# A change to a kernel

A Trainium2 kernel in raw Bass. Each change is traced through the code before it is run; then its result is given, and at the end why.

## The inputs

From the reference program:

~~~python
kernel_name = 'mk_vit_tower_postln_d2_tok_img1024_r4_194d34'
~~~

The reference program's inputs, by name, type and shape:

~~~text
x: float32 [8, 256, 64, 2]
L0_tok_log_dt: float32 [256]
L0_tok_inv_A_real: float32 [256, 64]
L0_tok_A_imag: float32 [256, 64]
L0_tok_B_ri: float32 [256, 64, 2]
L0_attn_Wqkv: float32 [256, 768]
L0_attn_Wout: float32 [256, 256]
L0_attn_head_scales: float32 [8]
L0_attn_head_dirs: float32 [8, 3]
L0_ffn_ln_g: float32 [256]
L0_ffn_ln_b: float32 [256]
L0_ffn_wq: float32 [256, 256]
L0_ffn_wk: float32 [256, 256]
L0_ffn_wv: float32 [256, 256]
L0_ffn_wo: float32 [256, 256]
L0_ffn_gate_w: float32 [8, 256]
L0_ffn_w1: float32 [8, 256, 1024]
L0_ffn_b1: float32 [8, 1024]
L0_ffn_w2: float32 [8, 1024, 256]
L0_ffn_b2: float32 [8, 256]
L1_attn_Wq: float32 [256, 128]
L1_attn_Wk: float32 [256, 128]
L1_attn_Wv: float32 [256, 256]
L1_attn_Wgk1: float32 [256, 16]
L1_attn_Wgk2: float32 [16, 128]
L1_attn_bgk2: float32 [128]
L1_attn_Wg: float32 [256, 256]
L1_attn_Wo: float32 [256, 256]
L1_attn_gw: float32 [64]
L1_ffn_W1: float32 [8, 256, 1024]
L1_ffn_b1: float32 [8, 1024]
L1_ffn_W2: float32 [8, 1024, 256]
L1_ffn_b2: float32 [8, 256]
L1_ffn_Wg: float32 [256, 8]
L1_ffn_bg: float32 [8]
~~~

## The kernel

This version passes the check below. Parts that the changes do not touch are left out, as marked.

~~~python
import numpy as np
from contextlib import ExitStack
import concourse.bass as bass
from concourse import mybir
fp32 = mybir.dt.float32
f32r = mybir.dt.float32r
bf16 = mybir.dt.bfloat16
i32 = mybir.dt.int32
u32 = mybir.dt.uint32
ALU = mybir.AluOpType
ACT = mybir.ActivationFunctionType
AX = mybir.AxisListType
P = 128
B, T, D = 8, 256, 256
N_STATE = 64
DC = D // P
LN_EPS = 1e-5
NEG = -1e30
class Counted:
    def __init__(self, eng, sem):
        self.eng, self.sem, self.n = eng, sem, 0
    def mark(self, ins):
        self.n += 1
        ins.then_inc(self.sem, 1)
        return ins
# ... lines 26 to 31 left out
class Weights:
    def __init__(self, nc, ctx, whole, io):
        def sb(name, shape):
            return ctx.enter_context(nc.sbuf_tensor(name, shape, fp32))
# ... lines 36 to 57 left out
        for dst, n in ((self.wq1, "wq"), (self.wk1, "wk"), (self.wv1, "wv"), (self.wo1, "wo")):
# ... lines 59 to 71 left out
def s4_tokens(nc, ctx, whole, x, log_dt, inv_a_real, a_imag, b_ri, h0, ident, xs, weights):
    CH, HF, NB, NA = B, T // P, 64, 4
# ... lines 74 to 78 left out
    def sb(name, shape, dt=fp32):
        return ctx.enter_context(nc.sbuf_tensor(name, shape, dt))
# ... lines 81 to 100 left out
    ps = [ctx.enter_context(nc.psum_tensor(f"s4_ps{i}", [P, 512], fp32)) for i in range(8)]
    def sem(n):
        return whole.enter_context(nc.semaphore(n))
# ... lines 104 to 109 left out
    steps, psteps, constants = sem("s4_steps"), sem("s4_psteps"), sem("s4_constants")
# ... lines 111 to 136 left out
    with nc.Block() as block:
# ... lines 138 to 159 left out
        def _(pool):
            nc.gpsimd.memset(ident[:, :], 0.0).then_inc(constants, 1)
            pool.wait_ge(constants, 1)
            nc.gpsimd.affine_select(out=ident[:, :], in_=ident[:, :], compare_op=ALU.not_equal, fill=1.0,
                                    base=0, pattern=[[-1, P]], channel_multiplier=1).then_inc(constants, 1)
# ... lines 165 to 175 left out
            rows = xs.shape[0] // P
# ... lines 177 to 252 left out
        def _(act):
            for k in range(5):
                act.wait_ge(transposed, k + 1)
                for i in range(4 if k < 4 else 2):
                    n = 4 * k + i
                    dst = cbt[:, n // CH, n % CH, :] if n < 2 * CH else dat[:, n - 2 * CH, :]
# ... lines 259 to 277 left out
        def _(pe):
# ... lines 279 to 287 left out
            for g in range(NG):
                pe.wait_ge(powers, g + 1)
                pe.wait_ge(negated, g + 1)
                for i in range(TI):
                    for part in range(2):
                        for j in range(J):
                            t = j * TI + i
                            for f in range(HF):
                                rows = slice(64 * f, 64 * f + 64)
# ... lines 297 to 321 left out
PAIRS = B // 2
NTB = 4
TOK = NTB * P
F0 = 1024
# ... lines 326 to 334 stand in the diff
        self.kind, self.pair, self.local, self.index = kind, pair, local, index
        self.causal = kind == "X0"
        self.heads = 8 if self.causal else 32
        self.quad = 2 if self.causal else 4
        self.vw = P // self.quad
        self.dim = 32 if self.causal else 8
        self.bb, self.head = local // self.heads, local % self.heads
        self.row = 32 * (self.head % 4)
        self.tile = self.head // 4
        self.lane = self.tile % 2
        self.n = self.head % 8
        self.group = index // 8
        self.half = (2 * pair + self.bb) % 3
        self.ends_group = local % 8 == 7
        self.ends_quad = local % self.quad == self.quad - 1
        self.first = first
class Plan:
    STAGES = {
        "Y3": [.9, 1.7, 1.7, 1.7, 1.7, 1.7, 1.7],
        "Y2": [.9, 1.7, 1.7, 2, 2, 2, 3, .9, 1.7, 1.7, 1.7, 1.7, 1.7, 1.7] + [.9] * 8,
        "Y1a": [.9, 1.7, 1.7, .9] + [1.7] * 16,
        "Y1b": [2, 2, 3, .9, 1.7, .9, 1.7, 1.7, 1.7, 1.7, 1.7, 1.7, 1, 1.4, 1.4, 1.5, 1.2, 1.2, 2, 3, 2, .9, 1.7, 1.7,
                2, 3],
# ... lines 358 to 370 stand in the diff
        self.units, self.slots, self.order = [], [], []
        self.base = {}
        self.stages = []
        for xs, ys in self.MACROS:
# ... lines 375 to 396 stand in the diff
            for w in y_new:
                marks.append(((at + w / 2) / sy, "y"))
                at += w
            self.order += [which for _, which in sorted(marks)]
        quads = 0
        for unit in self.units:
            unit.step = quads
            quads += unit.ends_quad
        self.steps = quads
# ... lines 406 to 414 stand in the diff
class BankUses:
    def __init__(self, stages):
        self.at, self.freed = {}, []
        act = dve = 0
        for stage, p in stages:
# ... lines 420 to 424 left out
    def of(stage):
        turned = [("0", 1, 0), ("1", 0, 1)]
        if stage == "Y3":
            return [("h_t" + n, a, d) for n, a, d in turned] + \
                [("q0", 1, 0), ("k0", 0, 1), ("q1", 1, 0), ("k1", 0, 1), ("v0", 1, 0), ("v1", 1, 0)]
        if stage == "Y2":
# ... lines 431 to 437 stand in the diff
                [use for e in range(E_IT) for use in [(f"up{e}{n}", 2, 0) for n in range(4)] +
                 [(f"down{e}{bb}", 0, 1) for bb in range(2)]]
        return [("h2_t" + n, a, d) for n, a, d in turned] + [("u", 1, 0), ("z", 0, 1)] + \
            [(f"vg{tb}", 2, 0) for tb in range(NTB)] + [("gq", 0, 1), ("gk", 0, 1), ("kt", 1, 0)] + \
            [(f"at{h}", 0, 1) for h in range(NHG)] + [("state", 0, 2 * NHG), ("o0", 1, 1), ("o1", 1, 1)] + \
            [("p2_t" + n, a, d) for n, a, d in turned] + [("p2_0", 0, 1), ("p2_1", 0, 1)]
    def full(self, name, p):
        return self.at[name, p] + 1
    def done(self, name, p):
        return self.freed[self.at[name, p]]
def main_loop(nc, ctx, whole, io, h0, x3, ident, weights):
    plan = Plan()
    uses = BankUses(plan.stages)
    def sb(name, shape, dt=fp32, c=ctx):
        return c.enter_context(nc.sbuf_tensor(name, shape, dt))
    wt = weights
    gp, gq = sb("gp", [P, DC, 8, 3]), sb("gq", [P, DC, 8])
    identb = sb("identb", [P, P], bf16)
# ... lines 456 to 463 stand in the diff
    hb = [sb(f"hb{i}", [P, NTB, D]) for i in range(2)]
# ... lines 465 to 472 stand in the diff
    pt = [sb(f"pt{i}", [P, 2 * T]) for i in range(PT_RING)]
    acc = [sb(f"acc{i}", [P, T]) for i in range(2)]
    mx = sb("mx", [P, 2, 3, 8])
# ... lines 476 to 481 stand in the diff
    sd = sb("sd", [P, 2, D])
    dr = sb("dr", [P, 2])
    shared = ExitStack()
    nat = {k: sb("nat_" + k, [P, 2, TOK], f32r, shared) for k in ("q_hi", "q_lo", "k_hi", "k_lo")}
# ... lines 486 to 489 left out
    qs, ks = sb("qs", [P, TOK]), sb("ks", [P, TOK])
    vg = sb("vg", [P, NTB, D])
    kT = sb("kT", [P, 2, P])
    u1 = sb("u1", [16, TOK])
    gz, gm, ge, gG = (g4[:, i, :] for i in range(4))
# ... lines 495 to 506 stand in the diff
    block = block_ctx.enter_context(nc.Block())
    @block.sync
    def _(sp):
        def load_ha(i):
            p = HA_USES[i][1]
            for bb in range(2):
                sp.dma_start(ha[:, 2 * bb:2 * bb + 2, :],
                             h0[:, p + PAIRS * bb, :].rearrange("(k p) d -> p k d", p=P)).then_inc(sg("ha_in"), 16)
        def load_w(p, i):
            if 4 * p + i >= 3:
                q, k = divmod(4 * p + i - 3, 4)
                sp.wait_ge(sg("y_full"), uses.full((f"up{k // 2}3", f"down{k // 2}1")[k % 2], q))
            dst, sem, _ = w_slot(p, i)
            name = ("L0_ffn_w1", "L0_ffn_w2")[i % 2]
            sp.dma_start(dst.rearrange("p (c n) -> p c n", n=(F0, D)[i % 2]),
                         rows_view(io[name][E_IT * p + i // 2])).then_inc(sem, 16)
        def load_b2(p):
            for e in range(E_IT):
                sp.dma_start(b2b[:, e, :], io["L0_ffn_b2"][E_IT * p + e].partition_broadcast(P))\
# ... lines 526 to 535 stand in the diff
                    if stage == "Y3":
                        sp.wait_ge(sg("y_full"), uses.full("h_t1", p))
                    else:
                        sp.wait_ge(sg("y_dve"), uses.done("p0_1", p)[1])
                    load_ha(i)
            if stage == "Y1a":
                load_w(p, 3)
                if p + 1 < PAIRS:
                    for i in range(3):
                        load_w(p + 1, i)
                    sp.wait_ge(sg("b2_used"), p + 1)
                    load_b2(p + 1)
            if stage == "Y1b":
                sp.wait_ge(sg("h3"), p + 1)
# ... lines 550 to 552 left out
        sp.wait_ge(sg("x3_out"), 32 * PAIRS)
    @block.gpsimd
    def _(pool):
        g = nc.gpsimd
        g.memset(onesr[:, :], 1.0).then_inc(constants, 1)
        g.tensor_copy(identb[:, :], ident[:, :]).then_inc(constants, 1)
# ... lines 559 to 580 stand in the diff
                continue
            n = len(ends)
            if n >= 2:
                pool.wait_ge(sg("av_done"), ends[n - 2])
            if unit.head == 0:
                pool.wait_ge(sg("y_act"), uses.done(f"w{unit.bb}", unit.pair)[0])
# ... lines 587 to 591 left out
            ends.append(unit.index + 8)
    @block.tensor
# ... lines 594 to 601 stand in the diff
                        pe.wait_ge(sg("y_act"), act)
                        pe.wait_ge(sg("y_dve"), dve)
                if not u.causal and u.head == 0:
# ... lines 605 to 660 stand in the diff
               skip_group_check=True).then_inc(sg(signal), 1)
        norms_asked, rows_asked = [0], [0]
        def maxima_t(group):
            pe.wait_ge(sg("mx_split"), group + 1)
            if norms_asked[0]:
                pe.wait_ge(sg("norm"), norms_asked[0])
            if rows_asked[0]:
                pe.wait_ge(sg("mrow"), rows_asked[0])
            for qb in range(2):
                last = tr(ps[5][:, T + qb * P:T + (qb + 1) * P], mx_hl[:, group % 2, qb, :].bitcast(fp32), ident[:, :])
            last.then_inc(sg("mt_full"), 1)
            rows_asked[0] = group + 1
        def values(u):
            k = u.step
            if k:
                pe.wait_ge(sg("acc"), k)
            pe.wait_ge(sg("st_exp"), u.index + 1)
            if not u.causal:
                pe.wait_ge(sg("padded"), pads[u.group])
            elif u.local == 1:
                pe.wait_ge(sg("y_act"), uses.done("v1", u.pair)[0])
            for kt in range(2):
                for i in range(u.quad):
                    w = plan.units[u.index - u.quad + 1 + i]
# ... lines 685 to 691 stand in the diff
                                  data[:, kt * T:(kt + 1) * T], start=kt == 0, stop=kt == 1)
            last.then_inc(sg("av_done"), u.quad)
        def outputs_t(u):
            pe.wait_ge(sg("acc"), u.step + 1)
            if norms_asked[0]:
                pe.wait_ge(sg("norm"), norms_asked[0])
            if rows_asked[0]:
                pe.wait_ge(sg("mrow"), rows_asked[0])
            for qb in range(2):
                last = tr(ps[5][:, qb * P:(qb + 1) * P], acc[u.step % 2][:, qb * P:(qb + 1) * P], ident[:, :])
            last.then_inc(sg("o_full"), 1)
            norms_asked[0] = u.step + 1
        pads, n = {}, 0
        for unit in plan.units:
            if not unit.causal and unit.n == 0:
                n += 1
                pads[unit.group] = n
# ... lines 709 to 721 stand in the diff
        def take(name, p):
            n = uses.at[name, p]
            if n >= 2:
                act, dve = uses.freed[n - 2]
                if act:
                    pe.wait_ge(sg("y_act"), act)
                if dve:
                    pe.wait_ge(sg("y_dve"), dve)
            return ps[6 + n % 2]
        def evicted(name, p):
            act, dve = uses.done(name, p)
            if act:
                pe.wait_ge(sg("y_act"), act)
# ... lines 735 to 742 left out
        def features(name, p, w, rows=P):
# ... lines 744 to 772 left out
        def y2(p):
            pe.wait_ge(sg("norm"), plan.norms["X0", p])
# ... lines 775 to 784 left out
            for n in range(2):
                tokens(f"w{n}", p, wt.wv1, n)
# ... lines 787 to 803 stand in the diff
            pe.wait_ge(sg("xf"), p + 1)
            transposes(yb, "xf_t", p)
# ... lines 806 to 834 left out
        def y1b(p):
# ... lines 836 to 863 left out
            for h2 in range(NHG // 2):
                banks = [take(f"at{2 * h2}", p), take(f"at{2 * h2 + 1}", p)]
# ... lines 866 to 880 left out
            for bb in range(2):
                bank = take(f"o{bb}", p)
                for k in range(2):
                    tb = 2 * bb + k
                    if k:
                        if bb == 0:
                            evicted("state", p)
                        mm(bank[:, D:], qs[:, tb * P:(tb + 1) * P], sd[:, bb, :], start=True, stop=False,
                           skip_group_check=True)
# ... lines 890 to 892 left out
                last.then_inc(sg("y_full"), 1)
# ... lines 894 to 900 left out
        def y_stream():
            pe.wait_ge(sg("b1_in"), 16)
            tr(ps[0][:, 0:8 * FT0], b1r[:, :], ident[0:8 * FT0, 0:8 * FT0]).then_inc(sg("b1_full"), 1)
            for stage, p in plan.stages:
# ... lines 905 to 931 stand in the diff
                        act.wait_ge(sg("av_done"), old.index - old.local % old.quad + old.quad)
# ... lines 933 to 938 stand in the diff
            return ps[6 + uses.at[name, p] % 2]
        def turned(name, p):
            sc.copy(tt[:, 0, :], full(name + "_t0", p)[:, :]).then_inc(sg("y_act"), 1)
        def pause(n):
            for _ in range(n):
                yield
# ... lines 945 to 959 stand in the diff
            turned("p0", p)
            yield from pause(7)
            sc.activation(tt[:, 0, :], full("xn_t0", p)[:, :], ACT.Identity, bias=wt.lnb[:, 0:1],
                          scale=wt.lng[:, 0:1]).then_inc(sg("y_act"), 1)
            yield
            for n in range(4):
                sc.copy(nat[("q_hi", "k_hi")[n % 2]][:, n // 2, :], full(f"n{n}", p)[:, :]).then_inc(sg("y_act"), 1)
                yield
            for n in range(2):
                half = (2 * p + n) % 3
                if 2 * p + n >= 3:
                    q, b = divmod(2 * p + n - 3, 2)
                    act.wait_ge(sg("av_done"), plan.base["X1", q] + 32 * (b + 1))
                sc.copy(v1[:, half, :, :], full(f"w{n}", p)[:, :].rearrange("p (b d) -> p b d", b=2))\
# ... lines 974 to 989 stand in the diff
            turned("xf", p)
            yield
            for e in range(E_IT):
                for n in range(4):
                    if n % 2:
                        for m in (n - 1, n):
                            bank = full(f"up{e}{m}", p)
                            for i in range(2):
                                f = 2 * m + i
                                sc.activation(hid[:, e, f, :], bank[:, i * T:(i + 1) * T], ACT.Gelu,
                                              bias=b1c[:, (E_IT * p + e) * FT0 + f:(E_IT * p + e) * FT0 + f + 1])\
                                    .then_inc(sg("y_act"), 1)
# ... lines 1002 to 1004 left out
        def y1b(p):
# ... lines 1006 to 1032 left out
            sc.activation(yb[:, :, :], yb[:, :, :], ACT.Exp, scale=-1.0).then_inc(sg("g_gate"), 1)
            sc.copy(kT[:, :, :], full("kt", p)[:, 0:2 * P].rearrange("p (b k) -> p b k", b=2)).then_inc(sg("y_act"), 1)
            yield from pause(4)
            for bb in range(2):
                sc.activation(tt[:, bb, :], full(f"o{bb}", p)[:, :], ACT.Square).then_inc(sg("y_act"), 1)
# ... lines 1038 to 1041 left out
        def y_stream():
            act.wait_ge(sg("b1_full"), 1)
            sc.copy(b1c[:, :], ps[0][:, 0:8 * FT0]).then_inc(sg("b1_in_place"), 1)
            for stage, p in plan.stages:
                yield from {"Y3": y3, "Y2": y2, "Y1a": y1a, "Y1b": y1b}[stage](p)
# ... lines 1047 to 1060 stand in the diff
            s.step(v.tensor_reduce(gq[:, c, :], gp[:, c], AX.X, ALU.add))
            s.step(v.tensor_tensor(gq[:, c, :], gq[:, c, :], wt.hsc[:, :], ALU.mult))
            s.step(v.tensor_tensor(gp[:, c], wt.dirs[:, :, :],
                                   gq[:, c, :].unsqueeze(2).to_broadcast([P, 8, 3]), ALU.mult))
            s.step(v.tensor_scalar(wt.wqkv0[:, c, 0:D], wt.wqkv0[:, c, 0:D], 32 ** -0.5, None, ALU.mult))
            s.step(v.tensor_tensor(wq[:, c, :, 0:3], wq[:, c, :, 0:3], gp[:, c], ALU.add))
        s.step(v.tensor_scalar(wt.wq1[:, :, :], wt.wq1[:, :, :], 8 ** -0.5, None, ALU.mult))
        s.mark(v.tensor_reduce(row_of[:, :], ident[:, :].rearrange("p (j r) -> p r j", j=4), AX.X, ALU.add))
# ... lines 1069 to 1083 stand in the diff
            s = Counted(dve, sg("x_steps"))
            def maximum(u):
                dve.wait_ge(sg("s_full"), u.index + 1)
                bank, blocks = ps[u.index % 2], 3 if u.causal else 2
                v.tensor_reduce(mx[:, u.group % 2, 0:blocks, u.n],
                                bank[:, 0:blocks * (P if u.causal else T)].rearrange("p (b k) -> p b k", b=blocks),
                                AX.X, ALU.max, negate=True).then_inc(sg("s_max"), 1)
            def split(u):
                i = u.group % 2
                dve.wait_ge(sg("s_max"), u.index + 1)
# ... lines 1094 to 1102 left out
            def normalise(u):
                dve.wait_ge(sg("o_full"), u.step + 1)
# ... lines 1105 to 1108 left out
                if u.pair and u.local == q - 1:
                    dve.wait_ge(sg("y_full"), uses.full("p0_t1" if u.causal else "p1_t1", u.pair - 1))
                v.tensor_tensor(heads_out[u.kind][:, 2 * u.bb:2 * u.bb + 2, h * u.dim:(h + q) * u.dim]
                                .rearrange("p b (h d) -> p b h d", h=q), o[:, :, :, 0:u.dim],
# ... lines 1113 to 1124 stand in the diff
        s = Counted(dve, sg("y_steps"))
        def full(name, p):
            dve.wait_ge(sg("y_full"), uses.full(name, p))
            return ps[6 + uses.at[name, p] % 2]
# ... lines 1129 to 1131 left out
        def turned(name, p):
            v.tensor_copy(tt[:, 1, :], full(name + "_t1", p)[:, :]).then_inc(sg("y_dve"), 1)
# ... lines 1134 to 1149 left out
        def add_projection(name, p, n, resid, normed):
            v.tensor_tensor(yb[:, 2 * n:2 * n + 2, :], full(f"{name}_{n}", p)[:, :].rearrange("p (b d) -> p b d", b=2),
                            resid[:, 2 * n:2 * n + 2, :], ALU.add).then_inc(sg("y_dve"), 1)
            dve.wait_ge(sg("y_dve"), uses.done(f"{name}_{n}", p)[1])
            if normed:
                statistics(yb, (2 * n, 2 * n + 1))
        def signal(name):
            s.sync()
            dve.sem_inc(sg(name), 1)
# ... lines 1159 to 1169 stand in the diff
            turned("p0", p)
            yield
            dve.wait_ge(sg("ha_in"), ha_loaded("Y2", p))
# ... lines 1173 to 1191 left out
            v.tensor_scalar(tt[:, 1, :], full("xn_t1", p)[:, :], wt.lng[:, 1:2], wt.lnb[:, 1:2], ALU.mult, ALU.add)\
                .then_inc(sg("y_dve"), 1)
            yield
            for n in range(4):
                w, bank = "qk"[n % 2], full(f"n{n}", p)
                dve.wait_ge(sg("y_act"), uses.done(f"n{n}", p)[0])
                v.tensor_tensor(nat[w + "_lo"][:, n // 2, :], bank[:, :], nat[w + "_hi"][:, n // 2, :].bitcast(fp32),
                                ALU.subtract).then_inc(sg("y_dve"), 1)
# ... lines 1200 to 1212 stand in the diff
            yield
            for n in range(2):
                add_projection("p1", p, n, h, False)
# ... lines 1216 to 1249 left out
            v.tensor_scalar(gz, bank[:, :], wt.bgk[:, 0:1], None, ALU.add).then_inc(sg("y_dve"), 1)
# ... lines 1251 to 1333 left out
def expert_mixture(nc, ctx, io, x3, xs, ys, out, ident):
    NTB = B * T // P
    E, F = 8, 1024
# ... lines 1337 to 1342 left out
    GR = 8
    def sb(name, shape, dt=fp32):
        return ctx.enter_context(nc.sbuf_tensor(name, shape, dt))
    sg = Signals(nc, ctx, "x")
    acc = sb("x_acc", [P, NTB, D])
# ... lines 1348 to 1353 left out
    pair = sb("x_pair", [P, GR, 2, D])
# ... lines 1355 to 1358 left out
    before, ones = sb("x_before", [P, P]), sb("x_ones", [P, P])
# ... lines 1360 to 1366 left out
    slotf, slot = sb("x_slotf", [P, 2, NTB]), sb("x_slot", [P, 2, NTB], u32)
    stats, mv = sb("x_stats", [P, NTB, 6]), sb("x_mv", [P, NTB, 2])
    rs = [sb(f"x_rs{i}", [P, GRP]) for i in range(3)]
    ps = [ctx.enter_context(nc.psum_tensor(f"x_ps{i}", [P, 512], fp32)) for i in range(8)]
    with nc.Block() as block:
# ... lines 1372 to 1428 left out
        def _(pe):
            mm, tr = nc.tensor.matmul, nc.tensor.transpose
# ... lines 1431 to 1440 left out
            def scores(g):
                for c in range(DC):
                    pe.wait_ge(sg(f"xT{c}"), g + 1)
                for k in range(GRP):
                    tb = g * GRP + k
                    for c in range(DC):
                        last = mm(ps[4][:, tb * E:(tb + 1) * E], xTr[:, g % 2, c, k * P:(k + 1) * P], wg[:, c, :],
                                  start=c == 0, stop=c == DC - 1)
                last.then_inc(sg("scores_full"), 1)
# ... lines 1450 to 1503 left out
        def _(act):
            sc = nc.scalar
# ... lines 1506 to 1537 left out
        def _(dve):
# ... lines 1539 to 1571 left out
            v.tensor_tensor(m2[:, :], m2[:, :], m1[:, :], ALU.subtract).then_inc(sg("two"), 1)
# ... lines 1573 to 1580 left out
            src, dst = sa, sc_
            for d in (1, 2, 4, 8):
                s.mark(v.tensor_copy(dst[:, 0:d, :], src[:, 0:d, :]))
                s.step(v.tensor_tensor(dst[:, d:, :], src[:, d:, :], src[:, 0:NTB - d, :], ALU.add))
                src, dst = dst, src
# ... lines 1586 to 1602 left out
            v.tensor_copy(slot[:, :, :], slotf[:, :, :]).then_inc(sg("slots"), 1)
# ... lines 1604 to 1625 left out
            for tb in range(1, NTB, 2):
                two = (tb - 1, tb)
# ... lines 1628 to 1650 left out
def two_layers(nc, io, out):
    h0 = nc.dram_tensor("h0", (T, B, D), fp32).ap()
    x3 = nc.dram_tensor("x3", (B, T, D), fp32).ap()
    TOP, E = 2, 8
    slots = ((TOP * B * T + E * (P - 1)) // P) * P
    xs = nc.dram_tensor("x_slots", (slots, D), fp32).ap()
    ys = nc.dram_tensor("y_slots", (slots, D), fp32).ap()
    with ExitStack() as whole:
        ident = whole.enter_context(nc.sbuf_tensor("ident", [P, P], fp32))
# ... lines 1660 to 1685 left out
~~~

## The check

Each version is built for the chip and then run in the instruction-level simulator with its race detector on. The run must end, and the outputs must be finite and agree with the reference within bounds. A version can fail by a data race, a semaphore race, a deadlock, NaN or inf, wrong values, a read of memory that it has not written, or a refusal by the build. The simulator fills memory that was never written with NaN and refuses most reads of bytes that still belong to an earlier tile.

## Change 1, to the kernel above

~~~diff
--- before.py
+++ after.py
@@ -326,9 +326,9 @@
 FT0 = F0 // P
 E_IT = 2
 NHG, DK, DV = 4, 32, 64
-ST_LAG = 14
-AV_LAG = ST_LAG + 2
-MT_LAG = 2
+ST_LAG = 5
+AV_LAG = ST_LAG + 1
+MT_LAG = 1
 PT_RING = 6
 class Unit:
     def __init__(self, kind, pair, local, index, first):
@@ -358,13 +358,12 @@
     }
     MACROS = (
         ((), (("Y3", 0),)),
-        ((("X0", 0), 20), ()),
-        ((), (("Y3", 1),)),
-        ((("X0", 1), 20), (("Y2", 0),)),
+        ((("X0", 0),), (("Y3", 1),)),
+        ((("X0", 1), 9), (44, ("Y2", 0))),
         ((("X1", 0), ("X0", 2)), (("Y3", 2), ("Y2", 1))),
-        ((("X1", 1), ("X0", 3)), (6, ("Y1a", 0), ("Y3", 3), ("Y1b", 0), ("Y2", 2))),
-        ((("X1", 2),), (6, ("Y1a", 1), ("Y1b", 1), ("Y2", 3))),
-        ((("X1", 3), 22), (24, ("Y1a", 2), ("Y1b", 2))),
+        ((("X1", 1), ("X0", 3)), (9, ("Y1a", 0), ("Y3", 3), ("Y1b", 0), ("Y2", 2))),
+        ((("X1", 2),), (9, ("Y1a", 1), ("Y1b", 1), ("Y2", 3))),
+        ((("X1", 3), 9), (25, ("Y1a", 2), ("Y1b", 2))),
         ((), (("Y1a", 3), ("Y1b", 3))),
     )
     def __init__(self):
@@ -375,22 +374,22 @@
             x_new = []
             for item in xs:
                 if isinstance(item, int):
-                    x_new += [(None, .6)] * item
+                    x_new += [((), 2.0)] * item
                     continue
                 kind, pair = item
                 self.base[kind, pair] = len(self.units)
-                for local in range(16 if kind == "X0" else 64):
-                    unit = Unit(kind, pair, local, len(self.units), self.base[kind, pair])
-                    self.units.append(unit)
-                    x_new.append((unit, 1.0))
+                for local in range(0, 16 if kind == "X0" else 64, 2):
+                    two = [Unit(kind, pair, local + i, len(self.units) + i, self.base[kind, pair]) for i in range(2)]
+                    self.units += two
+                    x_new.append((two, 2.0))
             gap = ys[0] if ys and isinstance(ys[0], int) else 0
             ys = ys[1:] if gap else ys
             y_new = [w for stage, _ in ys for w in self.STAGES[stage]]
             self.stages += ys
             sx, sy = sum(w for _, w in x_new), sum(y_new) + gap
             marks, at = [], 0.0
-            for unit, w in x_new:
-                self.slots.append(unit)
+            for two, w in x_new:
+                self.slots.append(two)
                 marks.append(((at + w / 2) / sx, "x"))
                 at += w
             at = float(gap)
@@ -406,9 +405,12 @@
         self.norms = {}
         for unit in self.units:
             self.norms[unit.kind, unit.pair] = unit.step + 1
-    def unit(self, slot, lag):
+    def two(self, slot, lag):
         at = slot - lag
-        return self.slots[at] if 0 <= at < len(self.slots) else None
+        return self.slots[at] if 0 <= at < len(self.slots) else ()
+    def last(self, slot, lag):
+        two = self.two(slot, lag)
+        return two[1] if two else None
     def weave(self, x, y):
         for which in self.order:
             next(x if which == "x" else y)
@@ -431,7 +433,8 @@
             return [("p0_t" + n, a, d) for n, a, d in turned] + [("p0_0", 0, 1), ("p0_1", 0, 1)] + \
                 [("xn_t" + n, a, d) for n, a, d in turned] + [(f"n{n}", 1, 1) for n in range(4)] + \
                 [("w0", 1, 0), ("w1", 1, 0)] + \
-                [(f"{which}s{bb}{j}", which == "q", which == "k") for bb in range(2) for j in range(4) for which in "qk"]
+                [(f"{which}s{bb}{j}", 1 - j % 2, j % 2) for bb in range(2) for j2 in (0, 2) for which in "qk"
+                 for j in (j2, j2 + 1)]
         if stage == "Y1a":
             return [("p1_t" + n, a, d) for n, a, d in turned] + [("p1_0", 0, 1), ("p1_1", 0, 1)] + \
                 [("xf_t" + n, a, d) for n, a, d in turned] + \
@@ -456,8 +459,8 @@
     mask_s, mask_t = sb("mask_s", [P, P], bf16), sb("mask_t", [P, P], bf16)
     mask_g = sb("mask_g", [P, P])
     onesr = sb("onesr", [P, T])
-    row_of, lane_rows = sb("row_of", [P, 32]), sb("lane_rows", [P, 2])
-    pick = sb("pick", [P, 2, P], f32r)
+    row_of, head_rows = sb("row_of", [P, 32]), sb("head_rows", [P, 8])
+    pick = sb("pick", [P, 8, P], f32r)
     spread = {k: sb("spread_" + k, [P, P], f32r) for k in ("q_hi", "q_lo", "k_hi", "k_lo")}
     PARTS = {"q_hi": (0, 2), "q_lo": (1, 3), "k_hi": (0, 3), "k_lo": (1, 2)}
     ha, yb, ob, tt = sb("ha", [P, NTB, D]), sb("yb", [P, NTB, D]), sb("ob", [P, NTB, D]), sb("tt", [P, DC, TOK])
@@ -465,8 +468,7 @@
     heads_out = {k: sb("heads_" + k, [P, NTB, D]) for k in ("X0", "X1")}
     stats, mv = sb("stats", [P, NTB, 6]), sb("mv", [P, NTB, 2])
     rs = [sb(f"rs{i}", [P, 16]) for i in range(3)]
-    qk0 = sb("qk0", [P, 2, DC, TOK])
-    v0 = sb("v0", [P, NTB, 8, 64])
+    qk0_, v0_ = sb("qk0", [P, 2, DC, TOK]), sb("v0", [P, NTB, 8, 64])
     q1, k1 = sb("q1", [P, 3, 8, T], f32r), sb("k1", [P, 3, 8, T], f32r)
     v1 = sb("v1", [P, 3, 2, D])
     vpad = sb("vpad", [P, 2, 2, 8, 32])
@@ -476,6 +478,10 @@
     mx_hl = sb("mx_hl", [P, 2, 2, P], f32r)
     mrow = sb("mrow", [P, 2, T], f32r)
     rc = sb("rc", [P, 8])
+    early = ExitStack()
+    qk0 = [sb("qk0_early", [P, 2, DC, TOK], fp32, early) if p == 1 else qk0_ for p in range(PAIRS)]
+    v0 = [sb("v0_early", [P, NTB, 8, 64], fp32, early) if p == 1 else v0_ for p in range(PAIRS)]
+    early.close()
     wexp = sb("wexp", [P, 3, DC * F0])
     b1r, b1c = sb("b1r", [8 * FT0, P]), sb("b1c", [P, 8 * FT0])
     b2b = sb("b2b", [P, E_IT, D])
@@ -495,12 +501,17 @@
     ps = [ctx.enter_context(nc.psum_tensor(f"ps{i}", [P, 512], fp32)) for i in range(8)]
     sg = Signals(nc, ctx, "m")
     constants, ready = sg("constants"), sg("ready")
-    N_CONST = 12
+    N_CONST = 13
     def w_slot(p, i):
         return wexp[:, (4 * p + i) % 3, :], sg(f"w_in{(4 * p + i) % 3}"), 16 * ((4 * p + i) // 3 + 1)
     HA_USES = [(s, p) for s, p in plan.stages if s in ("Y3", "Y2")]
     def ha_loaded(stage, p):
         return 32 * (HA_USES.index((stage, p)) + 1)
+    def half_free(p, bb):
+        if 2 * p + bb < 3:
+            return 0
+        q, b = divmod(2 * p + bb - 3, 2)
+        return plan.base["X1", q] + 32 * (b + 1)
     def rows_view(ap):
         return ap.rearrange("(c p) n -> p c n", p=P)
     block_ctx = ExitStack()
@@ -526,10 +537,12 @@
                     .then_inc(sg("b2_in"), 16)
         load_ha(0)
         sp.dma_start(b1r[:, :], io["L0_ffn_b1"].rearrange("e (c p) -> (e c) p", p=P)).then_inc(sg("b1_in"), 16)
-        for i in range(3):
-            load_w(0, i)
         load_b2(0)
         for stage, p in plan.stages:
+            if (stage, p) == ("Y3", 2):
+                sp.wait_ge(sg("av_done"), plan.base["X0", 1] + 16)
+                for i in range(3):
+                    load_w(0, i)
             if stage in ("Y3", "Y2"):
                 i = HA_USES.index((stage, p)) + 1
                 if i < len(HA_USES):
@@ -559,22 +572,24 @@
         g.memset(mask_s[:, :], 0.0).then_inc(constants, 1)
         g.memset(mask_t[:, :], 0.0).then_inc(constants, 1)
         g.memset(mask_g[:, :], 1.0).then_inc(constants, 1)
-        g.memset(v0[:, :, :, :], 0.0).then_inc(constants, 1)
+        for p in range(2):
+            g.memset(v0[p][:, :, :, :], 0.0).then_inc(constants, 1)
         g.memset(vpad[:, :, :, :, :], 0.0).then_inc(constants, 1)
         g.memset(sd[:, :, :], 0.0).then_inc(constants, 1)
         g.memset(mx_hl[:, :, :, :].bitcast(fp32), 0.0).then_inc(constants, 1)
-        pool.wait_ge(constants, 9)
+        pool.wait_ge(constants, 10)
         g.affine_select(out=mask_s[:, :], in_=mask_s[:, :], compare_op=ALU.is_ge, fill=NEG,
                         base=0, pattern=[[-1, P]], channel_multiplier=1).then_inc(constants, 1)
         g.affine_select(out=mask_t[:, :], in_=mask_t[:, :], compare_op=ALU.is_ge, fill=NEG,
                         base=0, pattern=[[1, P]], channel_multiplier=-1).then_inc(constants, 1)
         g.affine_select(out=mask_g[:, :], in_=mask_g[:, :], compare_op=ALU.is_ge, fill=0.0,
                         base=0, pattern=[[1, P]], channel_multiplier=-1).then_inc(constants, 1)
-        g.memset(v0[:, :, :, 32:33], 1.0).then_inc(sg("ones_col"), 1)
+        for p in range(2):
+            g.memset(v0[p][:, :, :, 32:33], 1.0).then_inc(sg("ones_col"), 1)
         for buf in range(2):
             for kt in range(2):
                 g.memset(vpad[:, buf, kt, :, 8:9], 1.0).then_inc(sg("ones_col"), 1)
-        pool.wait_ge(sg("ones_col"), 5)
+        pool.wait_ge(sg("ones_col"), 6)
         ends = []
         for unit in plan.units:
             if unit.causal or unit.n:
@@ -594,8 +609,9 @@
     def _(pe):
         mm, tr = nc.tensor.matmul, nc.tensor.transpose
         def x_slot(s):
-            u, v = plan.unit(s, 0), plan.unit(s, ST_LAG)
-            if u:
+            us, vs = plan.two(s, 0), plan.two(s, ST_LAG)
+            if us:
+                u = us[0]
                 if u.causal and u.local == 0:
                     for name in ("q1", "k1"):
                         act, dve = uses.done(name, u.pair)
@@ -605,56 +621,55 @@
                     act, dve = uses.done(f"ks{u.bb}3", u.pair)
                     pe.wait_ge(sg("y_act"), act)
                     pe.wait_ge(sg("y_dve"), dve)
-                if u.index >= 2:
-                    pe.wait_ge(sg("s_max"), u.index - 1)
-            if v:
-                if v.index >= 2:
-                    pe.wait_ge(sg("st_exp"), v.index - 1)
-                if v.n == 0:
-                    pe.wait_ge(sg("mrow"), v.group + 1)
+                if u.index:
+                    pe.wait_ge(sg("s_max"), u.index)
+            if vs:
+                if vs[0].index:
+                    pe.wait_ge(sg("st_exp"), vs[0].index)
+                pe.wait_ge(sg("mrow"), vs[0].group + 1)
             for i in range(2):
-                if v:
-                    scores_t(v, i)
-                if u:
-                    scores(u, i)
-                if v:
-                    add_maxima(v, i)
-            if u and u.causal:
-                mask_blocks(ps[u.index % 2], mask_s, "s_full")
-            if v and v.causal:
-                mask_blocks(ps[2 + v.index % 2], mask_t, "st_full")
+                for n in range(2):
+                    if vs:
+                        scores_t(vs[n], i)
+                    if us:
+                        scores(us[n], i)
+            for u in us:
+                if u.causal:
+                    mask_blocks(ps[u.index % 2], mask_s, "s_full")
+            for v in vs:
+                add_maxima(v)
+                if v.causal:
+                    mask_blocks(ps[2 + v.index % 2], mask_t, "st_full")
         def scores(u, qb):
             r, bank = slice(u.row, u.row + 32), ps[u.index % 2]
             if u.causal:
-                c = u.bb * T
+                c, qk = u.bb * T, qk0[u.pair]
                 mm(bank[:, 0:P] if qb == 0 else bank[:, P:3 * P],
-                   qk0[r, 0, u.tile, c + qb * P:c + (qb + 1) * P], qk0[r, 1, u.tile, c:c + (qb + 1) * P],
+                   qk[r, 0, u.tile, c + qb * P:c + (qb + 1) * P], qk[r, 1, u.tile, c:c + (qb + 1) * P],
                    start=qb == 0, stop=False, skip_group_check=True)
                 return
             last = mm(bank[:, qb * T:(qb + 1) * T], q1[r, u.half, u.tile, qb * P:(qb + 1) * P],
                       k1[r, u.half, u.tile, :], start=True, stop=True)
             if qb:
                 last.then_inc(sg("s_full"), 1)
-        def t_cols(v, kt):
-            if v.causal:
-                return slice(0, T) if kt == 0 else slice(T, 3 * P)
-            return slice(kt * T, (kt + 1) * T)
         def scores_t(v, kt):
             r, bank = slice(v.row, v.row + 32), ps[2 + v.index % 2]
             if v.causal:
-                c = v.bb * T
-                mm(bank[:, t_cols(v, kt)], qk0[r, 1, v.tile, c + kt * P:c + (kt + 1) * P],
-                   qk0[r, 0, v.tile, c + kt * P:c + T], start=kt == 0, stop=False, skip_group_check=True)
+                c, qk = v.bb * T, qk0[v.pair]
+                mm(bank[:, 0:T] if kt == 0 else bank[:, T:3 * P], qk[r, 1, v.tile, c + kt * P:c + (kt + 1) * P],
+                   qk[r, 0, v.tile, c + kt * P:c + T], start=kt == 0, stop=False, skip_group_check=True)
             else:
-                mm(bank[:, t_cols(v, kt)], k1[r, v.half, v.tile, kt * P:(kt + 1) * P], q1[r, v.half, v.tile, :],
-                   start=True, stop=False, skip_group_check=True)
-        def add_maxima(v, kt):
-            r, bank = slice(v.row, v.row + 4), ps[2 + v.index % 2]
-            rows = mrow[r, v.group % 2, kt * P if v.causal else 0:T]
-            last = mm(bank[:, t_cols(v, kt)], pick[r, v.lane, :], rows, start=False, stop=not v.causal,
-                      skip_group_check=True)
-            if kt and not v.causal:
-                last.then_inc(sg("st_full"), 1)
+                mm(bank[:, kt * T:(kt + 1) * T], k1[r, v.half, v.tile, kt * P:(kt + 1) * P], q1[r, v.half, v.tile, :],
+                   start=kt == 0, stop=False, skip_group_check=True)
+        def add_maxima(v):
+            bank, rows = ps[2 + v.index % 2], mrow[:, v.group % 2, :]
+            which = pick[:, 2 * (v.head % 4) + v.lane, :]
+            if v.causal:
+                mm(bank[:, 0:T], which, rows, start=False, stop=False, skip_group_check=True)
+                mm(bank[:, T:3 * P], which, mrow[:, v.group % 2, P:T], start=False, stop=False, skip_group_check=True)
+            else:
+                mm(bank[:, :].rearrange("p (k n) -> p k n", k=2), which, rows.unsqueeze(1).to_broadcast([P, 2, T]),
+                   start=False, stop=True, skip_group_check=True).then_inc(sg("st_full"), 1)
         def mask_blocks(bank, mask, signal):
             mm(bank[:, :].rearrange("p (b k) -> p b k", b=2)[:, :, 0:P], identb[:, :],
                mask[:, :].unsqueeze(1).to_broadcast([P, 2, P]), start=False, stop=True,
@@ -685,7 +700,7 @@
                     rows = ps[4][i * w.vw:(i + 1) * w.vw]
                     data = pt[w.index % PT_RING]
                     if w.causal:
-                        last = mm(rows[:, kt * P:T], v0[:, 2 * w.bb + kt, w.head, :],
+                        last = mm(rows[:, kt * P:T], v0[w.pair][:, 2 * w.bb + kt, w.head, :],
                                   data[:, 0:T] if kt == 0 else data[:, T:3 * P], start=kt == 0, stop=kt == 1)
                     else:
                         last = mm(rows[:, 0:T], vpad[:, (pads[w.group] - 1) % 2, kt, w.n, :],
@@ -709,13 +724,13 @@
         def x_stream():
             for s in range(len(plan.slots)):
                 x_slot(s)
-                u = plan.unit(s, MT_LAG)
+                u = plan.last(s, MT_LAG)
                 if u and u.ends_group:
                     maxima_t(u.group)
-                u = plan.unit(s, AV_LAG + 2)
+                u = plan.last(s, AV_LAG + 2)
                 if u and u.ends_quad:
                     outputs_t(u)
-                u = plan.unit(s, AV_LAG)
+                u = plan.last(s, AV_LAG)
                 if u and u.ends_quad:
                     values(u)
                 yield
@@ -787,17 +802,19 @@
                 yield
             evicted("n3", p)
             for bb in range(2):
-                for j in range(4):
-                    r = slice(32 * j, 32 * j + 32)
+                for j2 in (0, 2):
                     for which in "qk":
-                        bank = take(f"{which}s{bb}{j}", p)
+                        banks = [take(f"{which}s{bb}{j2 + i}", p) for i in range(2)]
                         for t in range(2):
                             for part in ("_hi", "_lo"):
-                                last = mm(bank[:, t * T:(t + 1) * T], spread[which + part][r, :],
-                                          nat[which + part][r, t, bb * T:(bb + 1) * T], start=part == "_hi",
-                                          stop=part == "_lo")
-                        last.then_inc(sg("y_full"), 1)
-                    yield
+                                for i in range(2):
+                                    r = slice(32 * (j2 + i), 32 * (j2 + i) + 32)
+                                    last = mm(banks[i][:, t * T:(t + 1) * T], spread[which + part][r, :],
+                                              nat[which + part][r, t, bb * T:(bb + 1) * T], start=part == "_hi",
+                                              stop=part == "_lo")
+                                    if t and part == "_lo":
+                                        last.then_inc(sg("y_full"), 1)
+                        yield
         def y1a(p):
             pe.wait_ge(sg("norm"), plan.norms["X1", p])
             yield from project(p, "p1", heads_out["X1"], wt.wo1)
@@ -905,27 +922,14 @@
                 yield from {"Y3": y3, "Y2": y2, "Y1a": y1a, "Y1b": y1b}[stage](p)
         pe.wait_ge(ready, 1)
         pe.wait_ge(constants, N_CONST)
-        pe.wait_ge(sg("ones_col"), 5)
+        pe.wait_ge(sg("ones_col"), 6)
         plan.weave(x_stream(), y_stream())
     @block.scalar
     def _(act):
         sc = nc.scalar
         def x_stream():
             for s in range(len(plan.slots)):
-                u = plan.unit(s, MT_LAG)
-                if u and u.ends_group:
-                    act.wait_ge(sg("mt_full"), u.group + 1)
-                    if u.group >= 2:
-                        act.wait_ge(sg("st_full"), 8 * (u.group - 1))
-                    sc.copy(mrow[:, u.group % 2, :], ps[5][:, T:]).then_inc(sg("mrow"), 1)
-                u = plan.unit(s, AV_LAG + 1)
-                if u and u.ends_quad:
-                    act.wait_ge(sg("av_done"), u.index + 1)
-                    if u.step >= 2:
-                        act.wait_ge(sg("o_full"), u.step - 1)
-                    sc.copy(acc[u.step % 2][:, :], ps[4][:, 0:T]).then_inc(sg("acc"), 1)
-                v = plan.unit(s, ST_LAG)
-                if v:
+                for v in plan.two(s, ST_LAG):
                     act.wait_ge(sg("st_full"), v.index + 1)
                     if v.index >= PT_RING:
                         old = plan.units[v.index - PT_RING]
@@ -933,6 +937,18 @@
                     wide = 3 * P if v.causal else 2 * T
                     sc.activation(pt[v.index % PT_RING][:, 0:wide], ps[2 + v.index % 2][:, 0:wide], ACT.Exp)\
                         .then_inc(sg("st_exp"), 1)
+                u = plan.last(s, MT_LAG)
+                if u and u.ends_group:
+                    act.wait_ge(sg("mt_full"), u.group + 1)
+                    if u.group >= 2:
+                        act.wait_ge(sg("st_full"), 8 * (u.group - 1))
+                    sc.copy(mrow[:, u.group % 2, :], ps[5][:, T:]).then_inc(sg("mrow"), 1)
+                u = plan.last(s, AV_LAG + 1)
+                if u and u.ends_quad:
+                    act.wait_ge(sg("av_done"), u.index + 1)
+                    if u.step >= 2:
+                        act.wait_ge(sg("o_full"), u.step - 1)
+                    sc.copy(acc[u.step % 2][:, :], ps[4][:, 0:T]).then_inc(sg("acc"), 1)
                 yield
         def full(name, p):
             act.wait_ge(sg("y_full"), uses.full(name, p))
@@ -945,15 +961,15 @@
         def y3(p):
             turned("h", p)
             yield
-            if p:
-                act.wait_ge(sg("st_full"), plan.base["X0", p - 1] + 16)
+            if p >= 2:
+                act.wait_ge(sg("st_full"), plan.base["X0", p - 1 - (p == 2)] + 16)
             for t in range(2):
-                sc.copy(qk0[:, 0, t, :], full(f"q{t}", p)[:, :]).then_inc(sg("y_act"), 1)
+                sc.copy(qk0[p][:, 0, t, :], full(f"q{t}", p)[:, :]).then_inc(sg("y_act"), 1)
                 yield from pause(2)
-            if p:
-                act.wait_ge(sg("av_done"), plan.base["X0", p - 1] + 16)
+            if p >= 2:
+                act.wait_ge(sg("av_done"), plan.base["X0", p - 1 - (p == 2)] + 16)
             for n in range(2):
-                sc.copy(v0[:, 2 * n:2 * n + 2, :, 0:32],
+                sc.copy(v0[p][:, 2 * n:2 * n + 2, :, 0:32],
                         full(f"v{n}", p)[:, :].rearrange("p (b h d) -> p b h d", b=2, h=8)).then_inc(sg("y_act"), 1)
                 yield
         def y2(p):
@@ -974,16 +990,14 @@
                     .then_inc(sg("y_act"), 1)
                 yield
             for bb in range(2):
-                for j in range(4):
-                    if j == 0:
-                        wait_half(p, bb)
-                    sc.copy(q1[:, (2 * p + bb) % 3, j::4, :],
-                            full(f"qs{bb}{j}", p)[:, :].rearrange("p (t n) -> p t n", t=2)).then_inc(sg("y_act"), 1)
-                    yield
-        def wait_half(p, bb):
-            if 2 * p + bb >= 3:
-                q, b = divmod(2 * p + bb - 3, 2)
-                act.wait_ge(sg("st_full"), plan.base["X1", q] + 32 * (b + 1))
+                if half_free(p, bb):
+                    act.wait_ge(sg("av_done"), half_free(p, bb))
+                for j in (0, 2):
+                    for which, dst in (("q", q1), ("k", k1)):
+                        sc.copy(dst[:, (2 * p + bb) % 3, j::4, :],
+                                full(f"{which}s{bb}{j}", p)[:, :].rearrange("p (t n) -> p t n", t=2))\
+                            .then_inc(sg("y_act"), 1)
+                        yield
         def y1a(p):
             turned("p1", p)
             yield from pause(3)
@@ -1047,14 +1061,14 @@
         act.wait_ge(ready, 1)
         sc.preload_act_table_set("natural_log_exp_and_others")
         act.wait_ge(constants, N_CONST)
-        act.wait_ge(sg("ones_col"), 5)
+        act.wait_ge(sg("ones_col"), 6)
         plan.weave(x_stream(), y_stream())
     @block.vector
     def _(dve):
         v = nc.vector
         s = Counted(dve, sg("prepared"))
         dve.wait_ge(wt.loaded, 16 * len(wt.loads))
-        dve.wait_ge(constants, 9)
+        dve.wait_ge(constants, 10)
         wq = wt.wqkv0[:, :, 0:D].rearrange("p c (h k) -> p c h k", h=8)
         for c in range(DC):
             s.step(v.tensor_tensor(gp[:, c], wq[:, c, :, 0:3], wt.dirs[:, :, :], ALU.mult))
@@ -1069,15 +1083,15 @@
         for k in spread:
             s.mark(v.memset(spread[k][:, :].bitcast(fp32), 0.0))
         s.sync()
-        for lane in range(2):
-            s.mark(v.tensor_reduce(lane_rows[:, lane:lane + 1], row_of[:, 2 * lane:2 * lane + 2], AX.X, ALU.add))
+        s.mark(v.tensor_reduce(head_rows[:, :].rearrange("p (h e) -> p h e", h=4),
+                               ident[:, :].rearrange("p (h e r) -> p h e r", h=4, r=2)[:, :, 0:2, :], AX.X, ALU.add))
         for k, parts in PARTS.items():
             for part in parts:
                 s.mark(v.tensor_copy(spread[k][:, :].rearrange("p (h q d) -> p h q d", h=4, q=4)[:, :, part, :],
                                      row_of[:, :].rearrange("p (h d) -> p h d", h=4)))
         s.sync()
-        for lane in range(2):
-            s.mark(v.tensor_scalar(pick[:, lane, :], onesr[:, 0:P], lane_rows[:, lane:lane + 1], None, ALU.mult))
+        for i in range(8):
+            s.mark(v.tensor_scalar(pick[:, i, :], onesr[:, 0:P], head_rows[:, i:i + 1], None, ALU.mult))
         s.sync()
         dve.sem_inc(ready, 1)
         def x_stream():
@@ -1113,12 +1127,11 @@
                                 rc[:, 0:2 * q].rearrange("p (b h) -> p b h", b=2).unsqueeze(3)
                                 .to_broadcast([P, 2, q, u.dim]), ALU.mult).then_inc(sg("norm"), 1)
             for t in range(len(plan.slots)):
-                u = plan.unit(t, 0)
-                if u:
+                for u in plan.two(t, 0):
                     maximum(u)
                     if u.ends_group:
                         split(u)
-                u = plan.unit(t, AV_LAG + 2)
+                u = plan.last(t, AV_LAG + 2)
                 if u and u.ends_quad:
                     normalise(u)
                 yield
@@ -1159,11 +1172,11 @@
         def y3(p):
             turned("h", p)
             yield
-            if p:
-                dve.wait_ge(sg("st_full"), plan.base["X0", p - 1] + 16)
+            if p >= 2:
+                dve.wait_ge(sg("st_full"), plan.base["X0", p - 1 - (p == 2)] + 16)
             for t in range(2):
                 yield
-                v.tensor_copy(qk0[:, 1, t, :], full(f"k{t}", p)[:, :]).then_inc(sg("y_dve"), 1)
+                v.tensor_copy(qk0[p][:, 1, t, :], full(f"k{t}", p)[:, :]).then_inc(sg("y_dve"), 1)
                 yield
             yield from pause(2)
         def y2(p):
@@ -1200,13 +1213,14 @@
                 yield
             yield from pause(2)
             for bb in range(2):
-                for j in range(4):
-                    if j == 0 and 2 * p + bb >= 3:
-                        q, b = divmod(2 * p + bb - 3, 2)
-                        dve.wait_ge(sg("st_full"), plan.base["X1", q] + 32 * (b + 1))
-                    v.tensor_copy(k1[:, (2 * p + bb) % 3, j::4, :],
-                                  full(f"ks{bb}{j}", p)[:, :].rearrange("p (t n) -> p t n", t=2)).then_inc(sg("y_dve"), 1)
-                    yield
+                if half_free(p, bb):
+                    dve.wait_ge(sg("av_done"), half_free(p, bb))
+                for j in (1, 3):
+                    for which, dst in (("q", q1), ("k", k1)):
+                        v.tensor_copy(dst[:, (2 * p + bb) % 3, j::4, :],
+                                      full(f"{which}s{bb}{j}", p)[:, :].rearrange("p (t n) -> p t n", t=2))\
+                            .then_inc(sg("y_dve"), 1)
+                        yield
         def y1a(p):
             h = hb[p % 2]
             turned("p1", p)
~~~

### Trace

1. Hunks in order.
- Lags: `ST_LAG = 5`, `AV_LAG = 6`, `MT_LAG = 1`. MACROS has new fillers and gaps.
- Plan: a slot now holds two units or `()`, each of weight 2.0. `unit()` becomes `two()` and `last()`.
- BankUses Y2: order and owner (ACT or DVE) of the qs/ks banks, ps[6] and ps[7].
- SBUF: `head_rows`, `pick` [P,8,P], `qk0`/`v0` lists with an early copy for p == 1 under `wexp`; N_CONST 13; `half_free`.
- SP: the first three `load_w` calls move to stage ("Y3", 2).
- Pool: memsets of both `v0` tensors; counts 10 and 6.
- PE: `x_slot` by pairs on ps[0..3], `add_maxima` with K=128, `v0[w.pair]`, x_stream lags, two-bank spread matmuls.
- ACT: exp before the mrow and acc copies; Y3 waits for p >= 2; q1/k1 copies of even j.
- DVE: `head_rows`, eight `pick` slices, paired maxima, Y3 waits, q1/k1 copies of odd j.

2. Constants. Pool increments `constants` twice for ident and for onesr/identb, then three masks, two v0, vpad, sd, mx_hl. The old thresholds 9 and 12 with one v0 memset become 10 and 13 with two. `ones_col` is 2 + 4 = 6. These agree.

3. `pick`. `ident` viewed as (h e r) with h=4, r=2 has e=16; `[:, :, 0:2, :]` takes columns 32h+2e+r. The reduction puts rows 32h+2e and 32h+2e+1 into `head_rows[:, 2h+e]`, and the reader uses `2 * (v.head % 4) + v.lane`. The old form used rows `row..row+4` with lane rows 2·lane and 2·lane+1, so the same rows are selected. Are the remaining mrow rows finite? `mx_hl` is memset to 0 and all 128 rows come through the transpose, so they contribute 0.

4. Accumulation bits. Non-causal `scores_t` now has `start=kt == 0` only. By the Trainium skill's PSUM page the first start clears the whole 2 KiB bank in the written quadrants. The kt=1 matmul finds its bits clear and overwrites; `add_maxima` then adds over both halves. Output is 2·256 = 512 columns, one bank. Row tiles: vs[0] writes ps[2] and vs[1] ps[3]; us[0] writes ps[0] and us[1] ps[1]. No bank gets two different 32-row tiles side by side. This closes.

5. qs/ks banks. The uses run bb, j2, which, j; PE takes j2 and j2+1 for each `which`, and increments `y_full` for i=0, then i=1. ACT evicts even j, DVE odd j, in the same order. Yields: PE 2·2·2 = 8, ACT 8, DVE 8, against `[.9] * 8`. This closes.

6. Early tensors. qk0_early is 2·2·512·4 = 8192 bytes and v0_early 4·8·64·4 = 8192; together 16384, under wexp's 3·2048·4 = 24576. The first `load_w` follows `av_done >= base["X0", 1] + 16`, so both X0 1 readers are finished. Y3 2 rewrites `qk0_` after st_full reaches X0 0's base + 16, and v0 after the matching av_done. This closes.

7. Steady x pipeline. At PE slot s, exp of pair s-6 is needed (ACT slot s-1). mrow of group g is copied at slot 4g+4 and needed at 4g+5. `values` needs acc of the prior causal step, from ACT slot s, whose av_done comes from PE slot s-1. Exp ring: pair k reuses pair k-3, whose quad ends by pair k-2, with values issued one slot earlier. No cycle inside x alone.

8. Cross waits between x and y must respect `weave`. Slot numbers: X0 0 takes slots 0..7 (macro 2), X0 1 takes 8..15, and nine empty ones are 16..24 (macro 3). X1 0 starts at 25.
PE's y2(0) begins `pe.wait_ge(sg("norm"), plan.norms["X0", 0])`. X0 0's last pair is slot 7, normalised at 7+8 = 15.
Where does that y step fall? Y2 sums to 24.4 + 7.2 = 31.6, so sy = 44 + 31.6 = 75.6, and its first mark is 44.45/75.6 = .588. x marks are (2i+1)/34: i=9 gives .559, i=10 gives .618. The first Y2 step therefore follows i=9, which is slot 17. The norm wait is met at slot 15.

9. The reverse dependency: does DVE need Y2 0 sooner? `normalise` holds
`if u.pair and u.local == q - 1: dve.wait_ge(sg("y_full"), uses.full("p0_t1" if u.causal else "p1_t1", u.pair - 1))`.
The definition of q is left out, but `h:h+q` heads, `rc[:, 0:2 * q]` and one call per quad make it the quad, 2 for X0. X0 1's first pair is slot 8, with last local 1, normalised at DVE slot 8+8 = 16. It waits for y_full of p0_t1 of Y2 0. Uses before that are 8 (Y3 0) + 8 (Y3 1), and p0_t1 is use 17 counted from zero, so the threshold is 18. Only PE's Y2 0 transposes bring it there, and they stand after PE slot 17.

10. Can PE get through slots 16 and 17?
Slot 16: `outputs_t` for step 8 waits norm >= 8. Steps 0..7 were normalised through slot 15, so it passes; then `norms_asked[0] = u.step + 1` = 9.
Slot 17: `plan.last(17, 8)` is slot 9's second unit, local 3, which ends a quad. `outputs_t` runs `pe.wait_ge(sg("norm"), norms_asked[0])`, that is norm >= 9.
The ninth norm increment is on DVE's `tensor_tensor` into heads_out for step 8, placed after the y_full >= 18 wait. DVE at slot 16 waits for PE's y step, and PE at slot 17 waits for DVE's slot 16. PE issues its own stream in order, so the y step cannot overtake.

11. Could one wait be met otherwise? `y_full` is raised only by PE y work in use order; after Y3 1 it stands at 16. `norm` is raised once per normalise, and DVE is stopped before the ninth. The other engines cannot break the cycle. The unchanged Y3 steps have 1+4+2 = 7 yields on ACT and on DVE, matching STAGES, so Y2 does not start a step early. In the earlier version Y2 0 had no gap and X0 1's first normalise came at index 19 of its macro, so the y step went first. The cycle comes with the gap of 44 and the shorter lag.

12. Other such places. X1 1: normalise at index 9 of macro 5; Y1a 0 is at 9.45/128.8·40, about 2.9, fine. X1 2: index 9 against 9.45/117.7·32, about 2.6, fine. X1 3: index 9; the y mark is 25.45/102.1 = .249, between x 9 (.232) and x 10 (.256). PE slot index 9 asks only for the previous norm, so that passes narrowly. `half_free` waits: values of X1 local 31 come at index 21, and the copies stand near 30 or later. Fine.

13. The one fault found is the cycle in macro 3: PE at slot 17 on norm >= 9, DVE at slot 16 on y_full >= 18. It depends on fixed program order, not on timing, and precedes any output. No ordering or value fault was found before it. The forecast is a hang.

Verdict before the run: it deadlocks (chance of passing: 7 in 100).

### Result

The version deadlocked.

~~~text
DeadlockException: Deadlock detected!
simulate(): machine quiescent with 18 timeline(s) still parked — deadlock:
  core 0 I-1171: parked on SemWait { wait: SyncWait { sync_type: semaphore, id: 127, ant_name: Some("m_y_dve"), wait_mode: sem_ge_imm, wait_value: Some(9), wait_reg: None }, receive_overhead_ns: 0 }
  core 0 I-1265: parked on SemWait { wait: SyncWait { sync_type: semaphore, id: 136, ant_name: Some("m_y_act"), wait_mode: sem_ge_imm, wait_value: Some(17), wait_reg: None }, receive_overhead_ns: 35 }
  core 0 I-1858: parked on SemWait { wait: SyncWait { sync_type: semaphore, id: 148, ant_name: Some("m_norm"), wait_mode: sem_ge_imm, wait_value: Some(9), wait_reg: None }, receive_overhead_ns: 12 }
  core 0 I-7379: parked on SemWait { wait: SyncWait { sync_type: semaphore, id: 126, ant_name: Some("m_y_full"), wait_mode: sem_ge_imm, wait_value: Some(17), wait_reg: None }, receive_overhead_ns: 8 }
[cut]
~~~

## Trying a fix

Steps 8 to 10 found it: `m_norm` 9 is PE at slot 17; `m_y_full` 17 awaits p0_t0, which PE never reaches. DVE's 18 is not in the cut message. The gap 44 is at fault: Y2 0 must start after slot 15 and before slot 17.

~~~diff
--- before.py
+++ after.py
@@ -360,5 +360,5 @@
         ((), (("Y3", 0),)),
         ((("X0", 0),), (("Y3", 1),)),
-        ((("X0", 1), 9), (44, ("Y2", 0))),
+        ((("X0", 1), 9), (27, ("Y2", 0))),
         ((("X1", 0), ("X0", 2)), (("Y3", 2), ("Y2", 1))),
         ((("X1", 1), ("X0", 3)), (9, ("Y1a", 0), ("Y3", 3), ("Y1b", 0), ("Y2", 2))),
~~~

With gap 27 the first Y2 mark is 27.45/58.6 = .468, between slot 15 (.441) and slot 16 (.5). Norm 8 comes from DVE slot 15, so PE can raise `y_full` to 18 before DVE slot 16 asks. Four Y2 steps precede slot 17 (.559). Macros 5 to 7 keep the right order. The remaining risk is a race or a value fault that the hang hid in the paired banks or early tensors; none shows in the printed lines. Chance of passing: 82 in 100.

The patched version passed the check.

The run confirms that with a gap of 27 the check passes; it was not run on a chip. The patch cures the fault: PE's first Y2 0 step now stands between slots 15 and 16, and no check or wait is changed. It gives up 17 units of the change's gap, so Y2 0 begins earlier beside X0 1. The printed waits show no other place to mend.

## Why change 1 failed

Each engine issues its woven program in order, so a step that raises a semaphore has to stand before the first slot at which its own engine waits on whatever that step releases. The rule comes from the code: program order and semaphore waits. The same waits would hang a chip.

Before the change, 20 empty slots let X0 0's norms finish inside its own macro. Y2 0, which had no gap, then started well ahead of X0 1's first normalise.

The trace in hindsight. The forecast of a hang was right. Steps 8 to 11 decided it, and their slots, thresholds and the .588 mark recount.

Step 2 is false in "Pool increments `constants` twice for ident": those two increments go to `sem("s4_constants")`. The main loop's own count is onesr 1, identb 1, masks 3, v0 2, vpad, sd and mx_hl 3, which makes 10, and three selects make 13.

Step 12's figures recount (128.8, 117.7, 102.1; .249 between .232 and .256), so the gap of 25 is no second cycle on the printed waits. The patched version keeps that gap and passes.

Steps 8 to 10, and the patch's claim that PE raises `y_full` to 18 in time, rest on partly left-out lines: the definition of `q` in normalise, PE's own Y3 steps, whose yields place its Y2 0, and the body of the projection that likely issues the p0 transposes. Both results agree with that reading.

To carry over. When a change alters lags, fillers or gaps in a woven schedule, place each cross-stream wait by slot number on every engine involved, and check that the step raising it comes before the first slot where the raising engine itself waits, directly or through other engines, on work that the blocked wait holds back.
